# A change to a kernel

A Trainium2 kernel in raw Bass. Each change is traced through the code before it is run; then its result is given, and at the end why.

## The inputs

From the reference program:

~~~python
kernel_name = 'mk_conv_preact_d4_conv_nchw48_r2_64373b'
~~~

The reference program's inputs, by name, type and shape:

~~~text
x: float32 [4, 48, 128, 128]
L0_conv_qkv_w: float32 [144, 48, 1, 1]
L0_conv_dw_w: float32 [144, 1, 3, 3]
L0_conv_proj_w: float32 [48, 48, 1, 1]
L0_conv_temperature: float32 [1, 1, 1]
L1_conv_down_w: float32 [48, 48, 5]
L1_conv_down_b: float32 [48]
L1_conv_right_w: float32 [48, 48, 5]
L1_conv_right_b: float32 [48]
L1_conv_left_w: float32 [48, 48, 5]
L1_conv_left_b: float32 [48]
L2_conv_down_w: float32 [48, 48, 5]
L2_conv_down_b: float32 [48]
L2_conv_right_w: float32 [48, 48, 5]
L2_conv_right_b: float32 [48]
L2_conv_left_w: float32 [48, 48, 5]
L2_conv_left_b: float32 [48]
L3_conv_W1: float32 [48, 16]
L3_conv_b1: float32 [16]
L3_conv_gamma: float32 [8]
L3_conv_beta: float32 [8]
L3_conv_dw_w: float32 [8, 1, 3, 3]
L3_conv_dw_b: float32 [8]
L3_conv_pw_w: float32 [8, 8, 1, 1]
L3_conv_pw_b: float32 [8]
L3_conv_W2: float32 [8, 48]
L3_conv_b2: float32 [48]
~~~

## The kernel

This version passes the check below. Parts that the changes do not touch are left out, as marked.

~~~python
from contextlib import ExitStack
import concourse.bass as bass
from concourse import mybir
ALU = mybir.AluOpType
ACT = mybir.ActivationFunctionType
AX = mybir.AxisListType.X
F32 = mybir.dt.float32
ds = bass.ds
NB, C, H, W = 4, 48, 128, 128
HALF = 64
P = HALF + C
LO, HI = slice(0, C), slice(HALF, P)
K2, J2 = H // 2, W // 2
SUB = K2 * J2
IMG = 2 * SUB
COLS = NB * IMG
BN = 512
NSTAT = IMG // BN
GN_EPS = 1e-5
NORM_FLOOR_SQ = 1e-24
IN_ROWS = 16
IN_COLS = IN_ROWS * W
LOADS = H // IN_ROWS
BLK = 8
NBLK = K2 // BLK
ZSUB = (BLK + 2) * J2
PAIRS = 4 * NBLK
QK = 2 * C
STEPS = H - 1
PASSES = 4
CHUNK = 2048
NCH = COLS // CHUNK
PER = IMG // CHUNK
GAP = 6
HELD = 2 * (K2 // 8) - GAP
TOK = 48
HID = 16
G = HID // 2
TCOLS = H * W * C // 128
TPAIRS = TCOLS // (2 * TOK)
GROUPS = TPAIRS // 4
GW = W + 2
WQ = 16
NQ = W // WQ
LN_EPS = 1e-5
TWO = 2
FOUR = 4
ONE = C
X_STATS = 1 + NB * LOADS
SLOTS = (0, 2, 5, 8, 11, 14)
N_CONST = 10
SAVES = 4
KEPT = 5
WORK = 13488
SLICE = 6
N_GATE = 7 + 2 * G
N_SCAN_DMA = 6 * 2 + 6 * 10
N_BAND = G * 3 * 5
ATT_LINKS = 8
MLP_LINKS = 10
EARLY = (12, 8, 12)
class Chain:
    def __init__(self, eng, sem):
        self.eng, self.sem, self.links, self.turn = eng, sem, 0, None
    def enter(self, turn, rate):
        self.turn, self.rate, self.first = turn, rate, self.links
    def leave(self, turns):
        assert self.links == self.first + self.rate, (self.links - self.first, self.rate)
        self.links, self.turn = self.first + turns * self.rate, None
    def link(self, ins):
        ins.then_inc(self.sem, 1)
        self.links += 1
        self.eng.wait_ge(self.sem, self.links if self.turn is None else self.turn * self.rate + self.links)
def build(nc, x, qkv_t, v_w, dw_t, dw_v, proj_t, temp, scan_w, scan_b,
          w1, b1, gamma, beta, gdw, gdw_b, gpw_t, gpw_b, w2, b2,
          ident_c, group_half_c, group_flat_c, saved, flat, out):
    with ExitStack() as ctx:
        def sb(name, shape):
            return ctx.enter_context(nc.sbuf_tensor(name, shape, F32))
        def sem(name):
            return ctx.enter_context(nc.semaphore(name))
        image = sb("image", [128, COLS])
        identp = sb("identp", [128, 130])
        group_half = sb("group_half", [P, P])
        group_tok = sb("group_tok", [P, 128])
        stats = sb("stats", [128, NB * NSTAT * 6])
        mean_var = sb("mean_var", [128, NB, 2])
        gn_mean = sb("gn_mean", [128, NB])
        gn_off = sb("gn_off", [128, NB])
        gn_sq = sb("gn_sq", [128, NB])
        gn_var = sb("gn_var", [128, NB])
        gn_std = sb("gn_std", [128, NB])
        gn_scale = sb("gn_scale", [128, NB])
        gn_shift = sb("gn_shift", [128, NB])
# ... lines 95 to 103 left out
        def cut(at, dims, parts=128):
            n = 1
            for m in dims:
                n *= m
            v = work[0:parts, at:at + n]
            if len(dims) == 2:
                v = v.rearrange("p (a b) -> p a b", a=dims[0])
            elif len(dims) == 3:
                v = v.rearrange("p (a b c) -> p a b c", a=dims[0], b=dims[1])
            return v
# ... lines 114 to 118 left out
        at = 8 * ZSUB
# ... lines 120 to 147 left out
        at = WORK - KEPT * CHUNK
# ... lines 149 to 155 left out
        at = 1024 + G * GW
# ... lines 157 to 163 left out
        at = WORK - KEPT * CHUNK
        hid_t = cut(at + 2048, [2048])
        dev, dev2, n_t, g_t, chm, spm = (cut(at + i * 1024, [1024]) for i in (0, 1, 4, 5, 6, 7))
# ... lines 167 to 170 left out
        gdw_sb = gates[:, 0:72]
        gam_sb, bet_sb, dwb_sb, pwb_sb, pwr_sb = (gates[:, 72 + 8 * i:80 + 8 * i] for i in range(5))
        band_tmp = [sb(f"band_tmp{i}", [128, 128])[:, :] for i in range(2)]
        pick = band_tmp[0][:, 0:WQ]
        w2r_sb = sb("w2r_sb", [128, TOK])
        b2_col = sb("b2_col", [128, 1])
        b2_tok = sb("b2_tok", [128, 3])
        tok_shift = sb("tok_shift", [128, NB, 3])
        bank = [ctx.enter_context(nc.psum_tensor(f"bank{i}", [128, 512], F32)) for i in range(8)]
        bank_gram, bank_small, bank_wt = bank[2], bank[3], bank[4]
        bank_out = bank[5:7]
        bank_gn = bank[7]
        bank_proj = bank[6:8] + bank[0:2]
        s_const = sem("s_const")
        s_gate_w = sem("s_gate_w")
        s_back_gap = sem("s_back_gap")
        s_gate_zero = sem("s_gate_zero")
        s_gate_const = sem("s_gate_const")
        s_pool = sem("s_pool")
        s_gap = sem("s_gap")
        s_zero = sem("s_zero")
        s_border = sem("s_border")
        s_load = [sem(f"s_load{i}") for i in range(FOUR)]
        s_split = sem("s_split")
        s_stat = sem("s_stat")
        s_dve = sem("s_dve")
        s_gn_v = sem("s_gn_v")
        s_gn_mm = sem("s_gn_mm")
        s_gn_std = sem("s_gn_std")
        s_gn = sem("s_gn")
# ... lines 201 to 227 left out
        s_taken = sem("s_taken")
# ... lines 229 to 247 left out
        s_proj = sem("s_proj")
        s_add = sem("s_add")
# ... lines 250 to 255 left out
        def own_wait(eng, semaphore, value):
            if isinstance(value, int):
                eng.wait_ge(semaphore, value)
                return
            value = eng.compute_val(value)
            eng.wait_ge(s_gap, 2)
            eng.wait_ge(semaphore, value)
        SCANS = [(True, False, 0, False), (False, False, 0, True), (True, True, 1, False), (False, True, 2, False)]
        def line(g, along_w, at):
            return image_l[:, g, at % 2, :, at // 2, :] if along_w else image_l[:, g, at % 2, at // 2, :, :]
        def step_at(forward, n):
            return (n, n + 1) if forward else (STEPS - n, STEPS - 1 - n)
        def piece(buf, t):
            if buf is image:
                g, n = t // NBLK, t % NBLK
                v = image[0:P, g * 2 * IMG:(g + 1) * 2 * IMG].rearrange("p (s n) -> p s n", s=2)
                return v[:, :, n * 2 * BN:(n + 1) * 2 * BN]
            return buf.rearrange("p (s n) -> p s n", s=2)
        def summed(t):
            return piece(image if t < HELD else back[t % GAP], t).rearrange("p s (n b) -> p b s n", b=2)
        def unsaved(eng, layer, t):
            if layer == 0:
                eng.wait_ge(*((s_save, 32) if t < NBLK else (s_raw[t % NBLK // 2], 32)))
            elif t < HELD:
                eng.wait_ge(s_keep[t // NBLK], 32 * (NBLK, HELD - NBLK)[t // NBLK])
        def rows_home(t):
            if t == 0:
                return nat.rearrange("p (b n) -> p b n", b=2)
            g, n = (t - 1) // NBLK, (t - 1) % NBLK
            v = image[0:P, g * 2 * IMG:(g + 1) * 2 * IMG].rearrange("p (b n) -> p b n", b=2)
            return v[:, :, n * 2 * BN:(n + 1) * 2 * BN]
        lines = flat.rearrange("b (c k q w) -> q b c k w", c=C, k=K2, q=2)
        def send_rows(queue, t, parity):
            g, n = t // NBLK, t % NBLK
            for i in range(2):
                queue.dma_start(lines[parity, 2 * g + i, :, n * BLK:(n + 1) * BLK, :],
                                rows_home(t)[(LO, HI)[parity], i, :].rearrange("p (k w) -> p k w", k=BLK))\
                    .then_inc(s_flat[g][i] if n else s_first[g], 16)
        def hidden_views(i):
            return (hid[:, i * 512:(i + 1) * 512].rearrange("p (g t c) -> p t g c", g=4, t=4),
                    bank[2 + i][:, :].rearrange("p (t g c) -> p t g c", t=4, g=4))
        TAPS = [(LO, 0, 0, 1), (LO, 1, 0, 0), (HI, 0, 0, 2), (HI, 1, 0, 1), (LO, 1, 1, 2), (HI, 0, 1, 0)]
        def conv_rows(sub):
            return [(0, 1, -1), (1, 0, 0), (2, 1, 0)] if sub == 0 else [(0, 0, 0), (1, 1, 0), (2, 0, 1)]
        @block.sync
        def _(sp):
            rows = x.rearrange("b c h w -> b c (h w)")
            sp.wait_ge(s_gap, 2)
            with sp.Fori(0, NB) as b:
                with sp.Fori(0, LOADS // FOUR) as q:
                    for m in range(FOUR):
                        sp.wait_ge(s_split, b * LOADS + q * FOUR + m + 1)
                        src = rows[ds(b, 1), :, ds(q * FOUR * IN_COLS + m * IN_COLS, IN_COLS)]
                        sp.dma_start(in_bufs[m % 2][(LO, HI)[m // 2], :],
# ... lines 310 to 317 left out
            for r in range(8):
                sp.dma_start(spread.rearrange("(c r) -> c r", r=8)[:, r:r + 1],
                             b2.rearrange("(c o) -> c o", o=1), allow_slow_non_contiguous=True)                    .then_inc(s_b2_spread, 16)
            for c in range(G):
                gate_consts.append((pwr_sb[c * WQ:(c + 1) * WQ, :], gpw_t[c].partition_broadcast(WQ)))
# ... lines 323 to 330 left out
            for t in range(6):
                for cols in (LO, HI):
                    sp.dma_start(scan_wt[ONE:ONE + 1, t, 1, cols], scan_b[:, t:t + 1].rearrange("c o -> o c"),
                                 allow_slow_non_contiguous=True).then_inc(s_scan_c, 16)
                    n_dma += 1
            for t in range(6):
# ... lines 337 to 357 left out
            def bring(t):
                g, n = t // NBLK, t % NBLK
                for half, rows in enumerate((LO, HI)):
                    src = saved[0][half].rearrange("c (g s n) -> c g s n", g=2, s=2)
                    sp.dma_start(piece(back[t % GAP], t)[rows],
                                 src[:, g, :, n * 2 * BN:(n + 1) * 2 * BN]).then_inc(s_back[t % GAP], 16)
            def save(t, signal):
                g, n = t // NBLK, t % NBLK
                for half, rows in enumerate((LO, HI)):
                    dst = saved[1][half].rearrange("c (g s n) -> c g s n", g=2, s=2)
                    sp.dma_start(dst[:, g, :, n * 2 * BN:(n + 1) * 2 * BN],
                                 piece(image if t < HELD else back[t % GAP], t)[rows]).then_inc(signal, 16)
            for t in range(GAP):
                bring(t)
# ... lines 372 to 381 left out
            def bring_kept(t):
                g, n = t // NBLK, t % NBLK
                for parity, rows in enumerate((LO, HI)):
                    sp.dma_start(kept[t % KEPT][rows, :].rearrange("p (w n) -> p w n", w=2),
                                 halves[:, :, g, parity, n * 2 * BN:(n + 1) * 2 * BN]).then_inc(s_x2[t % KEPT], 16)
            def bring_tokens(b):
                sp.wait_ge(s_taken, (1, 2, 4, 4)[b])
                sp.wait_ge(s_first[b // 2], 64)
                sp.wait_ge(s_flat[b // 2][b % 2], 32 * (NBLK - 1))
                sp.dma_start(toks[:, b, :], flat[b].rearrange("(p n) -> p n", p=128)).then_inc(s_tok[b], 16)
# ... lines 392 to 412 left out
            def residual(b):
                sp.wait_ge(s_xt_p, (b + 1) * GROUPS)
                sp.dma_start(toks[:, b, :].rearrange("p (c w) -> p c w", c=C), grid[b]).then_inc(s_res3[b % 2], 16)
# ... lines 416 to 418 left out
            for b in range(NB):
                if b + 1 < NB:
                    residual(b + 1)
                for f in range(2):
                    sp.wait_ge(s_add, FOUR + (2 * b + f + 1) * NQ)
                    part = slice(f * TOK // 2, (f + 1) * TOK // 2)
                    sp.dma_start(grid_out[b][:, part, :],
# ... lines 426 to 428 left out
        def _(pool):
            pool_chain = Chain(pool, s_pool)
            def ms(v, value):
                pool_chain.link(nc.gpsimd.memset(v, value))
# ... lines 433 to 484 left out
            for t in range(1, 2 * NBLK, 2):
                pool.wait_ge(s_back[t % GAP], 32 * (t // GAP + 1))
                dst = piece(image if t < HELD else back[t % GAP], t)
                nc.gpsimd.tensor_tensor(dst, piece(image, t), piece(back[t % GAP], t), ALU.add).then_inc(s_kept_p, 1)
            pool.wait_ge(s_late, 32 * GAP)
            pool.wait_ge(s_ready, 2 * (NBLK - 1))
            ms(w1_sb, 0.0)
            pool.dma_start(w1_sb[0:TOK, 0:HID], w1).then_inc(s_gate_const, 16)
            pool.dma_start(w1_sb[TOK:2 * TOK, HID:2 * HID], w1).then_inc(s_gate_const, 16)
            pool.dma_start(w1_sb[96:97, 0:HID], b1).then_inc(s_gate_const, 16)
            pool.dma_start(w1_sb[96:97, HID:2 * HID], b1).then_inc(s_gate_const, 16)
            pool.wait_ge(s_band, N_BAND)
            nc.gpsimd.tensor_copy(pick, ident[:, 0:WQ]).then_inc(s_band, 1)
            n = N_BAND + 1
            for c in range(1, G):
                pool.wait_ge(s_band, n)
                nc.gpsimd.tensor_tensor(pick, pick, ident[:, c * WQ:(c + 1) * WQ],
                                        ALU.add).then_inc(s_band, 1)
                n += 1
            pool.wait_ge(s_band, n)
# ... lines 505 to 509 left out
            pool.wait_ge(s_first[0], 64)
            pool.wait_ge(s_taken, 2)
            ms(n_pad, 0.0)
            pool.wait_ge(s_flat[0][1], 32 * (NBLK - 1))
# ... lines 514 to 516 left out
        def _(act):
# ... lines 518 to 525 left out
            def split(c):
                m, b, k0 = c % FOUR, c // LOADS, c % LOADS * BLK
                act.wait_ge(s_load[m], 16 * (c // FOUR + 1))
                for q, lanes, dst in ((1, C, HI), (0, HALF, slice(0, HALF))):
                    at = m // 2 * HALF
                    src = in_bufs[m % 2][at:at + lanes, :].rearrange("p (k s j q) -> p s k j q", k=BLK, s=2, j=J2)
                    last = nc.scalar.copy(image_l[dst, b // 2, :, k0:k0 + BLK, :, b % 2], src[:, :, :, :, q])
                last.then_inc(s_split, 1)
            for c in range(LOADS):
                split(c)
            def deviation(r, c0=0, c1=NB, parts=128):
                act.wait_ge(s_gn_v, 3 * r + 3)
                nc.scalar.activation(gn_std[0:parts, c0:c1], gn_var[0:parts, c0:c1], ACT.Sqrt).then_inc(s_gn_std, 1)
            deviation(0, 0, 1)
            def stage(b, n, m):
# ... lines 541 to 558 left out
            def norms(b):
                act.wait_ge(s_sm_v, 5 * b + 1)
                nc.scalar.activation(col[:, 2:3], col[:, 1:2], ACT.Sqrt).then_inc(s_sm_a, 1)
            def exponentials(b):
                act.wait_ge(s_sm_v, 5 * b + 3)
                nc.scalar.activation(probs, logits, ACT.Exp, bias=col[0:C, 5:6],
                                     accum_out=col[0:C, 6:7]).then_inc(s_sm_a, 1)
            act.wait_ge(s_gn, 1)
            act.wait_ge(s_border, 2)
            for n in range(NBLK):
# ... lines 569 to 573 left out
            deviation(1, 1, NB)
            act.wait_ge(s_gn, 2)
            def attention(b, last=False):
                for n in range(2):
# ... lines 578 to 613 left out
            def normalise(layer, t):
                act.wait_ge(s_gn, 2 * layer + 3 + t // NBLK)
                unsaved(act, layer, t)
                src = summed(t) if layer else piece(image, t).rearrange("p s (n b) -> p b s n", b=2)
                dst = piece(image, t).rearrange("p s (n b) -> p b s n", b=2)
                for i in range(2):
                    b = t // NBLK * 2 + i
                    last = nc.scalar.activation(dst[:, i], src[:, i], ACT.Identity, bias=gn_shift[0:P, b:b + 1],
                                                scale=gn_scale[0:P, b:b + 1])
                return last
# ... lines 624 to 628 left out
            def exchange(along_w, i, n):
                def part(rows, s):
                    v = image_l[rows, :, s, :, ds(i, 1), :] if along_w else image_l[rows, :, s, ds(i, 1), :, :]
                    return v.rearrange("p g k j b -> p g (k j) b")
                own_wait(act, s_swap, n + 1)
                nc.scalar.copy(swap_tmp[HI], part(LO, 1)).then_inc(s_swap, 1)
                own_wait(act, s_swap, n + 2)
                nc.scalar.copy(part(LO, 1), part(HI, 0)).then_inc(s_swap, 1)
                own_wait(act, s_swap, n + 3)
                nc.scalar.copy(part(HI, 0), swap_tmp[HI]).then_inc(s_swap, 1)
# ... lines 639 to 676 left out
            def take_tokens(b, g):
                act.wait_ge(s_xt_p, b * GROUPS + (g + 1))
                if g >= 4 or not isinstance(b, int) or b:
                    act.wait_ge(s_hid, b * 4 + g // 4)
                nc.scalar.copy(x_t[g % 4][0:96, :], bank[g % 2][0:96, :]).then_inc((s_xt_a, s_xt_v)[g % 2], 1)
            def gelu_twice(b):
                for i in range(4):
                    act.wait_ge(s_hid, b * 4 + (i + 1))
                    nc.scalar.activation(hid_t[:, i * 512:(i + 1) * 512], bank[2 + i][:, :], ACT.Gelu).then_inc(s_gelu, 1)
                act.wait_ge(s_gelu, b * 5 + 4)
                nc.scalar.activation(hid_t, hid_t, ACT.Gelu).then_inc(s_gelu, 1)
            def take_turned(b, first, dst):
                for i in range(2):
                    act.wait_ge(s_gt_p, b * 8 + (first + i))
                    nc.scalar.copy(dst[:, i * 512:(i + 1) * 512], bank[i][:, :]).then_inc(s_gt_a, 1)
            def affine(b):
                act.wait_ge(s_tok[b], 16)
                act.wait_ge(s_gn, 7 + b // 2)
                for j in range(3):
                    xn = toks[:, b, j * CHUNK:(j + 1) * CHUNK]
                    last = nc.scalar.activation(xn, xn, ACT.Identity, bias=tok_shift[:, b, j:j + 1],
                                                scale=gn_scale[:, b:b + 1])
                last.then_inc(s_xn, 1)
            def take_hidden(b):
                if b:
                    act.wait_ge(s_gate, 2 * b)
                for i in range(2):
                    act.wait_ge(s_hid_t, b * 4 + (i + 1))
                    nc.scalar.copy(*hidden_views(i)).then_inc(s_hid_a, 1)
            def mlp(b, more, even_more):
                early = EARLY[b] if more else 0
                for g in range(min(early, 6)):
                    take_tokens(b + 1, g)
                act.wait_ge(s_ln, b * 2 + 1)
                nc.scalar.activation(s4, s3, ACT.Sqrt).then_inc(s_ln_a, 1)
                for g in range(6, early):
                    take_tokens(b + 1, g)
                act.wait_ge(s_ln, b * 2 + 2)
                nc.scalar.copy(n_pad[:, :, 1:1 + W].rearrange("p c (q w) -> p q c w", q=NQ),
                               spm.rearrange("p (q c w) -> p q c w", q=NQ, c=G)).then_inc(s_ln_a, 1)
                take_turned(b, 1, n_t)
                for g in range(early, GROUPS if more else 0):
                    take_tokens(b + 1, g)
                take_turned(b, 7, g_t)
                if b == 0:
                    deviation(7, 2, NB, 128)
                if more:
                    gelu_twice(b + 1)
                    take_hidden(b + 1)
                if even_more:
                    affine(b + 2)
            act.wait_ge(s_flat[0][1], 32 * (NBLK - 1))
            for g in range(GROUPS):
                take_tokens(0, g)
            act.wait_ge(s_gate_zero, 4)
            act.wait_ge(s_res, NBLK + 4)
            gelu_twice(0)
            act.wait_ge(s_first[1], 64)
            take_hidden(0)
            affine(1)
# ... lines 737 to 739 left out
        def _(pe):
            mm = nc.tensor.matmul
            def group_sums(r, parts, groups, c0=0, c1=NB, which=(0, 1)):
                for i in which:
                    pe.wait_ge(s_gn_v, 3 * r + 1 + i)
                    mm(bank_gn[0:parts, i * NB + c0:i * NB + c1], groups, (mean_var[:, :, 0], gn_sq[:, :])[i][0:parts, c0:c1],
                       start=True, stop=True).then_inc(s_gn_mm, 1)
            pe.wait_ge(s_const, 16 * N_CONST)
            group_sums(0, P, group_half[:, :], 0, 1)
# ... lines 749 to 771 left out
                def gram_pair(i):
                    pe.wait_ge(s_qk_sb, pairs + (i + 1 + TWO))
                    if i == 0:
                        gram_free()
                    for c in range(4):
                        v = qk_sb[i % 2][:, c * QK:(c + 1) * QK]
                        last = mm(bank_gram[0:QK, 0:QK], v, v, start=(i == 0 and c == 0),
                                  stop=(i == PAIRS - 1 and c == 3))
                    last.then_inc(s_gram, 1)
# ... lines 781 to 787 left out
            def key_norms(b):
                own_wait(pe, s_sm_v, 5 * b + 2)
                mm(bank_small[0:C, 0:C], ones, gram_d[:, C:QK], start=True, stop=True).then_inc(s_sm_t, 1)
            def mixing(b):
                own_wait(pe, s_sm_v, 5 * b + 4)
                mm(bank_small[0:C, 64:64 + C], probs_n, proj_sb, start=True, stop=True).then_inc(s_sm_t, 1)
            def tap_weights(b):
                if not isinstance(b, int) or b == 0:
                    pe.wait_ge(s_wts, 2)
                pe.wait_ge(s_sm_v, 5 * b + 5)
                for t in range(9):
                    last = mm(bank_wt[0:P, t * C:(t + 1) * C], v_taps[:, t, :], mix_t, start=True, stop=True)
                last.then_inc(s_sm_t, 1)
# ... lines 801 to 822 left out
            def next_query_keys(b):
                query_keys(b * 2 * NBLK + NBLK, b * PAIRS + PAIRS,
                           {SLOTS[2] - 1: lambda: key_norms(b), SLOTS[4] - 1: lambda: mixing(b),
                            SLOTS[5] - 1: lambda: tap_weights(b)},
                           lambda: pe.wait_ge(s_sm_v, 5 * b + 1),
                           b * 4 * NBLK)
# ... lines 829 to 838 left out
            def step(layer, done, scan, n):
                forward, along_w, kind, _ = SCANS[scan]
                at, _ = step_at(forward, n)
                wt = scan_wt[:, 3 * layer + kind]
                if scan == 0 and at and at % 16 == 0:
                    pe.wait_ge(s_ready, layer * (NBLK - 1) + at // 16)
                for g in range(2):
                    pe.wait_ge(s_state[g], done + (layer * (PASSES * STEPS + 1) + 1))
                    src = line(g, along_w, at)
                    dst = bank[g][0:P, 0:2 * J2].rearrange("p (j b) -> p j b", b=2)
                    mm(dst, wt[:, 1], src, start=True, stop=False)
                    mm(dst[:, 1:J2, :], wt[:, 0], src[:, 0:J2 - 1, :], start=False, stop=False)
                    mm(dst[:, 0:J2 - 1, :], wt[:, 2], src[:, 1:J2, :], start=False, stop=True).then_inc(s_prod[g], 1)
            for layer in range(2):
                if layer:
                    group_sums(2 * layer + 2, P, group_half[:, :], 0, 2)
                group_sums(2 * layer + 3, P, group_half[:, :], 2, NB)
                if layer == 0:
                    pe.wait_ge(s_scan_c, 16 * N_SCAN_DMA)
                for scan in range(PASSES):
                    if scan == 2:
                        pe.wait_ge(s_swap, (2 * layer + 1) * 3 * K2 + 1)
                    for n in range(STEPS):
                        step(layer, scan * STEPS + n, scan, n)
            def token_sums(r, c0, c1):
                pe.wait_ge(s_gn_v, 3 * r + 1)
                mm(bank_gn[0:P, c0:c1], group_half[:, :], mean_var[0:P, c0:c1, 0], start=True, stop=True)
                mm(bank_gn[:, 2 * NB + c0:2 * NB + c1], group_tok[:, :], mean_var[0:P, c0:c1, 0],
                   start=True, stop=True).then_inc(s_gn_mm, 1)
                pe.wait_ge(s_gn_v, 3 * r + 2)
                mm(bank_gn[:, NB + c0:NB + c1], group_tok[:, :], gn_sq[0:P, c0:c1], start=True, stop=True).then_inc(s_gn_mm, 1)
            token_sums(6, 0, 2)
            pe.wait_ge(s_gate_const, 16 * 4)
            pe.wait_ge(s_gate_zero, 4)
            def tokens(b, g0, g1, after=True):
                def turn_tokens(g):
                    if g >= 2:
                        pe.wait_ge((s_xt_a, s_xt_v)[g % 2], b * (GROUPS // 2) + g // 2)
                    for t in range(4):
                        o = (4 * g + t) * 2 * TOK
                        last = nc.tensor.transpose(bank[g % 2][0:2 * TOK, t * 128:(t + 1) * 128],
                                                   toks[:, b, o:o + 2 * TOK], ident)
                    last.then_inc(s_xt_p, 1)
                def hidden(quad):
                    for sem_xt in (s_xt_a, s_xt_v):
                        pe.wait_ge(sem_xt, b * (GROUPS // 2) + (2 * quad + 2))
                    if after and quad % 2 == 0:
                        pe.wait_ge((s_hid_a, s_hid_v)[quad // 2], b * 2)
                    for m in range(4):
                        lanes = slice(m * 2 * HID, (m + 1) * 2 * HID)
                        last = mm(bank[2 + quad][lanes, :], w1_sb, x_t[m][0:97, :], start=True, stop=True)
                    last.then_inc(s_hid, 1)
# ... lines 891 to 895 left out
            def turn_hidden(b):
                pe.wait_ge(s_gelu, b * 5 + 5)
                for i in range(4):
                    for t in range(4):
                        o = i * 512 + t * 128
                        last = nc.tensor.transpose(bank[2 + i][:, t * 128:(t + 1) * 128], hid_t[:, o:o + 128], ident)
                    last.then_inc(s_hid_t, 1)
            def mlp(b, more):
                if more:
                    pe.wait_ge(s_xn, b + 2)
                    pe.wait_ge(s_add, b * 2 * NQ + FOUR)
                    tokens(b + 1, 0, EARLY[b])
                pe.wait_ge(s_ln, b * 2 + 2)
                for q in range(NQ):
                    last = nc.tensor.transpose(bank[q // 4][:, q % 4 * 128:(q % 4 + 1) * 128],
                                               spm[:, q * 128:(q + 1) * 128], ident)
                    if q % 4 == 3:
                        last.then_inc(s_gt_p, 1)
                pe.wait_ge(s_add, b * 2 * NQ + FOUR)
                pe.wait_ge(s_ln_a, b * 2 + 2)
                for c in range(G):
# ... lines 917 to 926 left out
                    if q % 4 == 3:
                        last.then_inc(s_gt_p, 1)
                if more:
                    pe.wait_ge(s_pw_used, b * 2 + 2)
                    tokens(b + 1, EARLY[b], GROUPS)
                for q in range(NQ):
                    if q % 4 == 0:
                        pe.wait_ge(s_gate, b * 2 + (q // 4 + 1))
                    last = nc.tensor.transpose(bank[q // 4][:, q % 4 * 128:(q % 4 + 1) * 128],
                                               chm[:, q * 128:(q + 1) * 128], ident)
                    if q % 4 == 3:
                        last.then_inc(s_gt_p, 1)
                if b == 0:
                    token_sums(7, 2, NB)
                    pe.wait_ge(s_gn, 8)
                for f in range(2):
                    for q in range(NQ):
                        if q in (0, 2) and f == 0:
                            pe.wait_ge(s_gt_a, b * 4 + (q // 2 + 3))
                        pe.wait_ge(s_add, b * 2 * NQ + (f * NQ + q + 1))
                        mm(bank_proj[q % 4][:, 0:TOK // 2 * WQ], g_t[:, q * 128:(q + 1) * 128],
                           w2_k[:, f * TOK // 2:(f + 1) * TOK // 2, :].rearrange("p a b -> p (a b)"),
                           start=True, stop=True).then_inc(s_proj, 1)
                        if more and f == 1 and q == 3:
                            turn_hidden(b + 1)
            pe.wait_ge(s_xn, 1)
            tokens(0, 0, GROUPS, False)
            pe.wait_ge(s_band, N_BAND + G + 1)
            turn_hidden(0)
            for b in range(NB):
                mlp(b, b + 1 < NB)
        @block.vector
        def _(dve):
            chain = Chain(dve, s_dve)
            link = chain.link
            v = nc.vector
            stat6 = stats[:, :].rearrange("p (b n) -> p b n", b=NB)
            def take_stats(parts, b, c, src):
                dst = stat6[0:parts, ds(b, 1), ds(c * 6, 6)].rearrange("p b n -> p (b n)")
                return v.bn_stats(dst, src)
            def group_norm(r, parts, n_stat, c0=0, c1=NB, which=(0, 1, 2)):
                with_ones, to_tokens = 2 <= r < 6, r >= 6
                p, c = slice(0, parts), slice(c0, c1)
                q = slice(0, 128) if to_tokens else p
                if 0 in which:
                    for b in range(c0, c1):
                        last = v.bn_aggr(mean_var[p, b, :], stat6[p, b, 0:6 * n_stat])
                    if to_tokens:
                        link(last)
                        last = v.tensor_scalar(mean_var[p, c, 0], mean_var[p, c, 0], b2_col[p, :], None, ALU.subtract)
                    last.then_inc(s_gn_v, 1)
                if 1 in which:
                    dve.wait_ge(s_gn_mm, 2 * r + 1)
                    link(v.tensor_copy(gn_mean[p, c], bank_gn[p, c]))
                    link(v.tensor_tensor(gn_off[p, c], mean_var[p, c, 0], gn_mean[p, c], ALU.subtract))
                    link(v.tensor_tensor(gn_sq[p, c], gn_off[p, c], gn_off[p, c], ALU.mult))
                    v.tensor_tensor(gn_sq[p, c], gn_sq[p, c], mean_var[p, c, 1], ALU.add).then_inc(s_gn_v, 1)
                if 2 in which:
                    dve.wait_ge(s_gn_mm, 2 * r + 2)
                    v.tensor_scalar(gn_var[q, c], bank_gn[q, NB + c0:NB + c1], GN_EPS, None, ALU.add).then_inc(s_gn_v, 1)
                    dve.wait_ge(s_gn_std, r + 1)
                    link(v.reciprocal(gn_scale[q, c], gn_std[q, c]))
                    if to_tokens:
                        link(v.scalar_tensor_tensor(out=gn_shift[:, c], in0=bank_gn[:, 2 * NB + c0:2 * NB + c1],
                                                    scalar=-1.0, in1=gn_scale[:, c], op0=ALU.mult, op1=ALU.mult))
                        for b in range(c0, c1):
                            last = v.scalar_tensor_tensor(out=tok_shift[:, b, :], in0=b2_tok[:, :],
                                                          scalar=gn_scale[:, b:b + 1],
                                                          in1=gn_shift[:, b:b + 1].to_broadcast([128, 3]),
                                                          op0=ALU.mult, op1=ALU.add)
                        last.then_inc(s_gn, 1)
                    elif with_ones:
                        link(v.tensor_scalar(gn_scale[p, c], gn_scale[p, c], live_row[:, :], None, ALU.mult))
                        link(v.scalar_tensor_tensor(out=gn_shift[p, c], in0=gn_mean[p, c], scalar=-1.0,
                                                    in1=gn_scale[p, c], op0=ALU.mult, op1=ALU.mult))
                        v.tensor_scalar(gn_shift[p, c], gn_shift[p, c], one_row, None, ALU.add).then_inc(s_gn, 1)
                    else:
                        v.scalar_tensor_tensor(out=gn_shift[p, c], in0=gn_mean[p, c], scalar=-1.0, in1=gn_scale[p, c],
                                               op0=ALU.mult, op1=ALU.mult).then_inc(s_gn, 1)
                    dve.wait_ge(s_gn, r + 1)
            v.memset(b2_col[:, :], 0.0).then_inc(s_b2_zero, 1)
            v.memset(bank_out[0][:, :], 0.0)
            v.memset(bank_out[1][:, :], 0.0)
            v.memset(gn_std[:, :], 1.0)
            v.memset(gn_var[:, :], 1.0).then_inc(s_stat, 1)
            dve.wait_ge(s_const, 16 * N_CONST)
            link(v.tensor_scalar(live_row[:, :], one_row, -1.0, 1.0, ALU.mult, ALU.add))
# ... lines 1014 to 1024 left out
            def x_stats(c):
                dve.wait_ge(s_split, c + 1 + FOUR)
                for s in range(2):
                    at = s * SUB + c % LOADS * BN
                    b = c // LOADS
                    last = take_stats(P, b, c % LOADS * 2 + s, image_n[:, b // 2, b % 2, at:at + BN])
                last.then_inc(s_stat, 1)
# ... lines 1032 to 1039 left out
            def take_pair(pairs, i):
                dve.wait_ge(s_qk, pairs + (i + 1 + 4))
                dve.wait_ge(s_gram, pairs + (i + 1))
                v.tensor_copy(qk_sb[i % 2], bank[i % 2][:, 0:4 * QK]).then_inc(s_qk_sb, 1)
            def softmax_step(b, t):
                if t == 0:
# ... lines 1046 to 1077 left out
            def pack(stages, n, sides=(0, 1)):
                dve.wait_ge(s_stage, stages + (n + 1))
                for side in sides:
                    src = (HI, LO)[side]
                    rows = blk_n[n % 2][src, :].rearrange("p (s n) -> p s n", s=2)
                    v.tensor_copy(blk_2[n % 2][HI, side], rows[:, :, J2:(BLK + 1) * J2])
                    v.tensor_copy(blk_2[n % 2][LO, side, 0], rows[:, 1, 0:BLK * J2])
                    last = v.tensor_copy(blk_2[n % 2][LO, side, 1], rows[:, 0, J2:(BLK + 1) * J2])
                    last.then_inc(s_pack, 1)
            def add_block(b, n, staged, between=None):
                for sub in range(2):
                    dve.wait_ge(s_conv, b * 2 * NBLK + 2 * n + (2 * NBLK + sub + 1))
                    if staged is not None:
                        dve.wait_ge(s_stage, staged)
                    dst = image_n[:, b // 2, b % 2, ds(sub * SUB + n * BN, BN)]
                    v.tensor_tensor(dst, dst, bank_out[sub][0:P, :], ALU.add).then_inc(s_x1, 1)
                    dve.wait_ge(s_x1, b * 2 * NBLK + 2 * n + (sub + 1 + TWO))
                    last = take_stats(P, b, 2 * n + sub, dst)
                    if between and sub == 0:
                        between()
                return last
# ... lines 1099 to 1106 left out
            def take_all(b):
                for i in range(PAIRS):
                    take_pair(b * PAIRS + PAIRS, i)
                    if i % 4 in (1, 2) and i // 4 < NBLK - 1:
                        pack(b * 2 * NBLK + NBLK, i // 4 + 1, (i % 4 - 1,))
                    if i == PAIRS - 3:
                        pack(b * 2 * NBLK + 2 * NBLK, 0)
                    if i in SLOTS:
                        softmax_step(b, SLOTS.index(i))
# ... lines 1116 to 1139 left out
            def step(layer, done, scan, n):
                forward, along_w, kind, ahead = SCANS[scan]
                _, at = step_at(forward, n)
                src = (at - 1) % H if ahead else at
                if scan == 0 and at % 16 == 0:
                    dve.wait_ge(s_ready, layer * (NBLK - 1) + at // 16)
                for g in range(2):
                    dve.wait_ge(s_prod[g], done + (layer * PASSES * STEPS + 1))
                    prod = bank[g][0:P, 0:2 * J2].rearrange("p (j b) -> p j b", b=2)
                    v.tensor_tensor(line(g, along_w, at), prod, line(g, along_w, src), ALU.add).then_inc(s_state[g], 1)
            for layer in range(2):
                if layer:
                    def sums(t):
                        dve.wait_ge((s_kept_v, s_kept_p)[t % 2], t // 2 + 1)
                        for i in range(2):
                            for q in range(2):
                                last = take_stats(P, t // NBLK * 2 + i, t % NBLK * 2 + q, summed(t)[:, i, q])
                        return last
                    for t in range(0, 2 * NBLK, 2):
                        dve.wait_ge(s_back[t % GAP], 32 * (t // GAP + 1))
                        dst = piece(image if t < HELD else back[t % GAP], t)
                        v.tensor_tensor(dst, piece(image, t), piece(back[t % GAP], t), ALU.add).then_inc(s_kept_v, 1)
                        if t % NBLK:
                            sums(t - 1)
# ... lines 1164 to 1184 left out
            def relayout(t):
                g, n = t // NBLK, t % NBLK
                dve.wait_ge(s_x2[t % KEPT], 32 * (t // KEPT + 1))
                if t:
                    dve.wait_ge(s_res, t)
                state = image[0:P, g * 2 * IMG:(g + 1) * 2 * IMG].rearrange("p (w n) -> p w n", w=2)
                state = state[:, :, n * 2 * BN:(n + 1) * 2 * BN].rearrange("p w (n b) -> p b w n", b=2)
                o = rows_home(t).rearrange("p b (n w) -> p b w n", w=2)
                x2 = kept[t % KEPT].rearrange("p (w n b) -> p b w n", w=2, b=2)
                for i in range(2):
                    last = v.scalar_tensor_tensor(out=o[:, i], in0=state[:, i], scalar=b2_col[0:P, :], in1=x2[:, i],
                                                  op0=ALU.add, op1=ALU.add)
                last.then_inc(s_res, 1)
            def rows_stats(t, images=(0, 1)):
                g, n = t // NBLK, t % NBLK
                dve.wait_ge(s_res, t + 1)
                for i in images:
                    for h in range(2):
                        last = take_stats(P, 2 * g + i, 2 * n + h, rows_home(t)[:, i, h * BN:(h + 1) * BN])
                return last
# ... lines 1205 to 1210 left out
            for i in range(2):
                for t in range(NBLK):
                    last = rows_stats(t, (i,))
                last.then_inc(s_taken, 1)
            dve.wait_ge(s_taken, 2)
            group_norm(6, P, NSTAT, 0, 2)
            per_w = [128, W, G]
# ... lines 1218 to 1223 left out
            def affine(b):
                for j in range(3):
                    xn = toks[:, b, j * CHUNK:(j + 1) * CHUNK]
                    last = v.tensor_scalar(xn, xn, gn_scale[:, b:b + 1], tok_shift[:, b, j:j + 1], ALU.mult, ALU.add)
                last.then_inc(s_xn, 1)
            def take_hidden(b):
                for k in range(2, 4):
                    dve.wait_ge(s_hid_t, b * 4 + (k + 1))
                    v.tensor_copy(*hidden_views(k)).then_inc(s_hid_v, 1)
            def row_norm(b, i):
# ... lines 1234 to 1239 left out
                elif i == 1:
                    link(v.tensor_tensor(dev2, dev, dev, ALU.mult))
                    link(v.tensor_reduce(s2, dev2_v, AX, ALU.add))
                    v.tensor_scalar(s3, s2, 1.0 / G, LN_EPS, ALU.mult, ALU.add).then_inc(s_ln, 1)
                elif i == 2:
                    dve.wait_ge(s_ln_a, 2 * b + 1)
                    link(v.reciprocal(s5, s4))
                    link(v.tensor_tensor(dev2_v, dev_v, s5.unsqueeze(2).to_broadcast(per_w), ALU.mult))
                elif i == 3:
                    link(v.tensor_tensor(dev2_v, dev2_v, gam_sb.unsqueeze(1).to_broadcast(per_w), ALU.mult))
                    v.tensor_tensor(spm_v.rearrange("p q c w -> p q w c"),
                                    dev2.rearrange("p (q w f) -> p q w f", q=NQ, f=G),
                                    bet_sb.unsqueeze(1).unsqueeze(1).to_broadcast([128, NQ, WQ, G]),
                                    ALU.add).then_inc(s_ln, 1)
            def mlp(b, more, behind=None):
                for i in range(4):
                    row_norm(b, i)
                    if behind and i == 1:
                        behind(NBLK + 3)
                for t in range(4, NBLK if behind else 0):
                    last = behind(NBLK + t)
                    if t == NBLK - 1:
                        last.then_inc(s_taken, 2)
                x1_v = x1.rearrange("p (q w) c -> p q c w", q=NQ)
                for i in range(2):
                    c4 = [128, NQ, 4, WQ]
                    part = spm_v[:, :, 4 * i:4 * i + 4, :]
                    dve.wait_ge(s_gt_p, 8 * b + (3 + i))
                    link(v.tensor_tensor(part, bank[6 + i][:, :].rearrange("p (c q w) -> p q c w", c=4, q=NQ),
                                         dwb_sb[:, 4 * i:4 * i + 4].unsqueeze(1).unsqueeze(3).to_broadcast(c4),
                                         ALU.add))
                    link(v.tensor_tensor(part, part, x1_v[:, :, 4 * i:4 * i + 4, :], ALU.mult))
                for i in range(2):
                    q4 = [128, 4, G, WQ]
                    part = chm_v[:, 4 * i:4 * i + 4]
                    dve.wait_ge(s_gt_p, 8 * b + (5 + i))
                    v.tensor_tensor(part, bank[i][:, :].rearrange("p (q c w) -> p q c w", q=4, c=G),
                                    pwb_sb.unsqueeze(1).unsqueeze(3).to_broadcast(q4), ALU.add).then_inc(s_pw_used, 1)
                    dve.wait_ge(s_pw_used, 2 * b + (i + 1))
                    v.tensor_tensor(part, part, spm_v[:, 4 * i:4 * i + 4], ALU.mult).then_inc(s_gate, 1)
                if b == 0:
                    dve.wait_ge(s_taken, 4)
                    group_norm(7, P, NSTAT, 2, NB)
                dve.wait_ge(s_res3[b % 2], 16 * (b // 2 + 1))
                for f in range(2):
                    for q in range(NQ):
                        dve.wait_ge(s_proj, b * 2 * NQ + (f * NQ + q + 1))
                        dst = toks[:, ds(b, 1), :].rearrange("p b (c w) -> p (b c) w", c=C)
                        dst = dst[:, f * TOK // 2:(f + 1) * TOK // 2, q * WQ:(q + 1) * WQ]
                        v.tensor_tensor(dst, dst, bank_proj[q % 4][:, 0:TOK // 2 * WQ].rearrange("p (c w) -> p c w", w=WQ),
                                        ALU.add).then_inc(s_add, 1)
                        if more and f == 1 and q == 5:
                            take_hidden(b + 1)
            relayout(NBLK)
            relayout(NBLK + 1)
            dve.wait_ge(s_tok[0], 16)
            affine(0)
            for t in range(NBLK + 2, 2 * NBLK):
                relayout(t)
            for t in range(3):
                last = rows_stats(NBLK + t)
            link(last)
            dve.wait_ge(s_gate_zero, 4)
            dve.wait_ge(s_gate_w, 16 * N_GATE)
# ... lines 1304 to 1308 left out
def kernel(**inputs):
# ... lines 1310 to 1339 left out
    aps = {k: nc.dram_tensor(f"in_{k}", t.shape, F32, kind="ExternalInput").ap() for k, t in arrays.items()}
    saved = [nc.dram_tensor(f"saved{i}", (2, C, COLS), F32).ap() for i in range(2)]
    flat = nc.dram_tensor("flat_rows", (NB, C * H * W), F32).ap()
    out = nc.dram_tensor("out_0", (NB, C, H, W), F32, kind="ExternalOutput").ap()
# ... lines 1344 to 1347 left out
~~~

## The check

Each version is built for the chip and then run in the instruction-level simulator with its race detector on. The run must end, and the outputs must be finite and agree with the reference within bounds. A version can fail by a data race, a semaphore race, a deadlock, NaN or inf, wrong values, a read of memory that it has not written, or a refusal by the build. The simulator fills memory that was never written with NaN and refuses most reads of bytes that still belong to an earlier tile.

## Change 1, to the kernel above

~~~diff
--- before.py
+++ after.py
@@ -180,7 +180,7 @@
         bank_gram, bank_small, bank_wt = bank[2], bank[3], bank[4]
         bank_out = bank[5:7]
         bank_gn = bank[7]
-        bank_proj = bank[6:8] + bank[0:2]
+        bank_proj = [(bank[6], bank[0], bank[1])] + [(bank[6], bank[7], bank[0], bank[1])] * (NB - 1)
         s_const = sem("s_const")
         s_gate_w = sem("s_gate_w")
         s_back_gap = sem("s_back_gap")
@@ -718,10 +718,11 @@
                 for g in range(early, GROUPS if more else 0):
                     take_tokens(b + 1, g)
                 take_turned(b, 7, g_t)
+                if more:
+                    gelu_twice(b + 1)
                 if b == 0:
                     deviation(7, 2, NB, 128)
                 if more:
-                    gelu_twice(b + 1)
                     take_hidden(b + 1)
                 if even_more:
                     affine(b + 2)
@@ -860,13 +861,16 @@
                         pe.wait_ge(s_swap, (2 * layer + 1) * 3 * K2 + 1)
                     for n in range(STEPS):
                         step(layer, scan * STEPS + n, scan, n)
-            def token_sums(r, c0, c1):
-                pe.wait_ge(s_gn_v, 3 * r + 1)
-                mm(bank_gn[0:P, c0:c1], group_half[:, :], mean_var[0:P, c0:c1, 0], start=True, stop=True)
-                mm(bank_gn[:, 2 * NB + c0:2 * NB + c1], group_tok[:, :], mean_var[0:P, c0:c1, 0],
-                   start=True, stop=True).then_inc(s_gn_mm, 1)
-                pe.wait_ge(s_gn_v, 3 * r + 2)
-                mm(bank_gn[:, NB + c0:NB + c1], group_tok[:, :], gn_sq[0:P, c0:c1], start=True, stop=True).then_inc(s_gn_mm, 1)
+            def token_sums(r, c0, c1, which=(0, 1)):
+                if 0 in which:
+                    pe.wait_ge(s_gn_v, 3 * r + 1)
+                    mm(bank_gn[0:P, c0:c1], group_half[:, :], mean_var[0:P, c0:c1, 0], start=True, stop=True)
+                    mm(bank_gn[:, 2 * NB + c0:2 * NB + c1], group_tok[:, :], mean_var[0:P, c0:c1, 0],
+                       start=True, stop=True).then_inc(s_gn_mm, 1)
+                if 1 in which:
+                    pe.wait_ge(s_gn_v, 3 * r + 2)
+                    mm(bank_gn[:, NB + c0:NB + c1], group_tok[:, :], gn_sq[0:P, c0:c1],
+                       start=True, stop=True).then_inc(s_gn_mm, 1)
             token_sums(6, 0, 2)
             pe.wait_ge(s_gate_const, 16 * 4)
             pe.wait_ge(s_gate_zero, 4)
@@ -936,17 +940,17 @@
                                                chm[:, q * 128:(q + 1) * 128], ident)
                     if q % 4 == 3:
                         last.then_inc(s_gt_p, 1)
-                if b == 0:
-                    token_sums(7, 2, NB)
-                    pe.wait_ge(s_gn, 8)
                 for f in range(2):
                     for q in range(NQ):
                         if q in (0, 2) and f == 0:
                             pe.wait_ge(s_gt_a, b * 4 + (q // 2 + 3))
-                        pe.wait_ge(s_add, b * 2 * NQ + (f * NQ + q + 1))
-                        mm(bank_proj[q % 4][:, 0:TOK // 2 * WQ], g_t[:, q * 128:(q + 1) * 128],
+                        n = f * NQ + q
+                        pe.wait_ge(s_add, b * 2 * NQ + n + 1 + FOUR - len(bank_proj[b]))
+                        mm(bank_proj[b][n % len(bank_proj[b])][:, 0:TOK // 2 * WQ], g_t[:, q * 128:(q + 1) * 128],
                            w2_k[:, f * TOK // 2:(f + 1) * TOK // 2, :].rearrange("p a b -> p (a b)"),
                            start=True, stop=True).then_inc(s_proj, 1)
+                        if b == 0 and f == 0 and q in (1, 4):
+                            token_sums(7, 2, NB, (q // 4,))
                         if more and f == 1 and q == 3:
                             turn_hidden(b + 1)
             pe.wait_ge(s_xn, 1)
@@ -977,7 +981,7 @@
                     last.then_inc(s_gn_v, 1)
                 if 1 in which:
                     dve.wait_ge(s_gn_mm, 2 * r + 1)
-                    link(v.tensor_copy(gn_mean[p, c], bank_gn[p, c]))
+                    link(v.tensor_copy(gn_mean[p, c], bank_gn[p, c0:c1]))
                     link(v.tensor_tensor(gn_off[p, c], mean_var[p, c, 0], gn_mean[p, c], ALU.subtract))
                     link(v.tensor_tensor(gn_sq[p, c], gn_off[p, c], gn_off[p, c], ALU.mult))
                     v.tensor_tensor(gn_sq[p, c], gn_sq[p, c], mean_var[p, c, 1], ALU.add).then_inc(s_gn_v, 1)
@@ -1260,6 +1264,9 @@
                     last = behind(NBLK + t)
                     if t == NBLK - 1:
                         last.then_inc(s_taken, 2)
+                if b == 0:
+                    dve.wait_ge(s_taken, 4)
+                    group_norm(7, P, NSTAT, 2, NB, (0,))
                 x1_v = x1.rearrange("p (q w) c -> p q c w", q=NQ)
                 for i in range(2):
                     c4 = [128, NQ, 4, WQ]
@@ -1277,17 +1284,17 @@
                                     pwb_sb.unsqueeze(1).unsqueeze(3).to_broadcast(q4), ALU.add).then_inc(s_pw_used, 1)
                     dve.wait_ge(s_pw_used, 2 * b + (i + 1))
                     v.tensor_tensor(part, part, spm_v[:, 4 * i:4 * i + 4], ALU.mult).then_inc(s_gate, 1)
-                if b == 0:
-                    dve.wait_ge(s_taken, 4)
-                    group_norm(7, P, NSTAT, 2, NB)
                 dve.wait_ge(s_res3[b % 2], 16 * (b // 2 + 1))
                 for f in range(2):
                     for q in range(NQ):
                         dve.wait_ge(s_proj, b * 2 * NQ + (f * NQ + q + 1))
                         dst = toks[:, ds(b, 1), :].rearrange("p b (c w) -> p (b c) w", c=C)
                         dst = dst[:, f * TOK // 2:(f + 1) * TOK // 2, q * WQ:(q + 1) * WQ]
-                        v.tensor_tensor(dst, dst, bank_proj[q % 4][:, 0:TOK // 2 * WQ].rearrange("p (c w) -> p c w", w=WQ),
+                        proj = bank_proj[b][(f * NQ + q) % len(bank_proj[b])][:, 0:TOK // 2 * WQ]
+                        v.tensor_tensor(dst, dst, proj.rearrange("p (c w) -> p c w", w=WQ),
                                         ALU.add).then_inc(s_add, 1)
+                        if b == 0 and (f, q) in ((0, 3), (1, 0)):
+                            group_norm(7, P, NSTAT, 2, NB, (f + 1,))
                         if more and f == 1 and q == 5:
                             take_hidden(b + 1)
             relayout(NBLK)
~~~

### Trace

1. The hunks in order.
 - `bank_proj`: for b=0 the banks are (6, 0, 1); for b=1..3 they are (6, 7, 0, 1).
 - Act `mlp`: `gelu_twice(b + 1)` now precedes `deviation(7, ...)`. It touches `hid_t`, banks 2..5 and `s_gelu`.
 - PE `token_sums` gains `which`, which splits its two halves (bank 7, `s_gn_v`, `s_gn_mm`).
 - PE projection: the `token_sums(7)` block and `pe.wait_ge(s_gn, 8)` leave the front. The `s_add` threshold and the bank index change, and the halves of `token_sums` follow q=1 and q=4 of f=0.
 - DVE `group_norm`: `bank_gn[p, c]` becomes `bank_gn[p, c0:c1]`.
 - DVE `mlp`: part 0 moves ahead of the gate arithmetic. Parts 1 and 2 follow adds (0,3) and (1,0), and the adds use the new bank index.

2. Indexing of `bank_proj`. Each entry is a tuple of PSUM tensors, and `[(…3)] + [(…4)] * (NB - 1)` has 4 entries. PE uses `for b in range(NB)`. The DVE call of `mlp` is left out, but its body indexes `s_res3[b % 2]`, a Python list, so b is an integer there too. Both engines compute (f*8+q) % len, so they agree. The width is 24*16=384 columns, inside one bank.

3. Reuse threshold. `s_add` carries an offset of FOUR, as the output wait `FOUR + (2 * b + f + 1) * NQ` shows; its source is not printed. For b=0 the wait is n+1+4-3 = n+2.
 - n=0 asks 2, which the offset 4 covers.
 - n=3 asks 5, one add done: add 0 has read bank 6, and bank 6 is the target.
 - n=8 asks 10, six adds, so add 5 has read bank 1 (8%3=2 and 5%3=2).
 - n=15 asks 17, 13 adds: add 12 has read bank 6.
 - For b≥1 the wait is b*16+n+1 as before, with four banks. The change from three to four banks between b=0 and b=1 passes `pe.wait_ge(s_add, b * 2 * NQ + FOUR)` = 20 at the start of `mlp(1)`, so all sixteen adds are done.

4. Does the earlier arrival at banks 0 and 1 overtake Act? In b=0, n=1 writes bank 0 and n=2 writes bank 1, one matmul sooner than before. Act copies bank 0 then bank 1 in `take_turned(b, 7, g_t)`, raising `s_gt_a` to 3 and 4. PE waits for 3 at q=0 and for 4 at q=2. Bank 0 is thus read before n=1, and bank 1 before n=2. Columns of `g_t` for q=0..3 come from the first copy, and for q=4..7 from the second. Both waits fall in time.

5. Bank 7 on its way in. Its last use before `token_sums(7)` is the band result, read by DVE as `bank[6 + i]`. Those reads precede the `s_gate` increments, and PE waits for `s_gate` 1 and 2 before the `chm` transposes. The b=0 projection never names bank 7, so nothing overwrites the statistics between the halves.

6. Counts for round 7. Before it, `s_gn_v` is 21, `s_gn_mm` 14, `s_gn_std` 7 and `s_gn` 7.
 - DVE part 0: `s_gn_v` 22, before the gates.
 - PE after n=1: waits 22, writes columns 2:4 and 10:12 of bank 7, `s_gn_mm` 15. The first of the two matmuls carries no increment, but the Trainium skill's TensorE page says matmuls complete in program order.
 - DVE after add 3: waits 15, copies `bank_gn[p, 2:4]` (the same slice as before), fills `gn_sq`, `s_gn_v` 23.
 - PE after n=4: waits 23, writes columns 6:8, `s_gn_mm` 16.
 - DVE after add 8: waits 16, writes `gn_var`, `s_gn_v` 24.
 - Act `deviation(7)`: waits 24, raises `s_gn_std` to 8.
 - DVE finishes with `s_gn` 8. Each part runs once, and all counts meet their waits.

7. Bank conflict on bank 7? The Trainium skill's PSUM page makes any two engines on one bank and quadrant at once an error. DVE reads bank 7 in part 1 only after `s_gn_mm` 15, and PE writes it next only after `s_gn_v` 23, posted behind the linked `tensor_copy`. Part 2 reads it after 16, while PE works on n=9 onward in banks 6, 0, 1, and on banks 2..5 in `turn_hidden(1)`. The next band write sits behind `s_add` 20, and those adds follow part 2 on DVE, whose reads end in linked instructions. No overlap is left.

8. Written bits. The second half uses `start=True` in bank 7 while columns 10:12 still await a read. By the PSUM page only the bits are cleared, and the data remain. No non-start matmul follows there, so `gn_shift` reads good values.

9. Does the removed `pe.wait_ge(s_gn, 8)` guard anything else? It kept bank 7 from projection n=1, and that use is gone for b=0. Image 2's scaled tokens are guarded separately: Act `affine(2)` waits `s_gn` 8, then PE waits `s_xn` 3.

10. Can a circle form?
 - PE stops after n=4 for 23, which needs adds 0..3; projections 0..3 are already issued, and n=3 needs only add 0.
 - DVE stops after add 8 for 16, raised by PE after n=4, then for Act.
 - Act reaches `deviation(7)` after `gelu_twice(1)`, which waits `s_hid` 5..8. PE posts those in `tokens(1, ...)` before the projection.
 - PE `turn_hidden(1)` after n=11 waits `s_gelu` 10, already reachable. Act `take_hidden(1)`, which depends on it, comes after the deviation. DVE `take_hidden(1)` follows add 13, with projections through n=11 independent of it and the rest fed by adds.
 The order runs forward.

11. Is `gelu_twice(1)` too early for its memory? `hid_t` is at+2048..4096, disjoint from `g_t`, `chm` and `spm`. PE's `turn_hidden(0)` precedes `tokens(1)` in matmul order, so `s_hid` 5 shows its reads done. Banks 2..5 were freed through the `s_hid_a`/`s_hid_v` waits inside `hidden`. The kept piece under `hid_t` was released by `s_res` 12 before `gelu_twice(0)`.

12. Part 0's inputs. `last.then_inc(s_taken, 2)` on the final `behind` comes just before `dve.wait_ge(s_taken, 4)`, so the stats of images 2 and 3 are complete. `mean_var` columns 2:4 have no pending reader. `gn_scale`, `gn_shift` and `tok_shift` for 2:4 are disjoint from column 1, which Act's `affine(1)` reads. `gn_mean` and `gn_sq` see no other writer between parts, as the adds touch only `toks`.

13. Weighing. The riskiest access is the b=0 projection n=1 into bank 0, closed by `pe.wait_ge(s_gt_a, b * 4 + (q // 2 + 3))` at q=0. Next is bank 7 held across the projections, closed by its absence from `bank_proj[0]` and by the `s_add` 20 wait. Left-out lines leave a small residue. The forecast is a pass.

Verdict before the run: it passes the check (chance of passing: 92 in 100).

### Result

The version passed the check. It also gave the right result on a Trainium2 chip.

## Why change 1 passed

A near version failed with a data race:

~~~text
PsumBankConflict: PSUM bank conflict (core 0): DVE READ(bank7) and the earlier PE WRITE(bank7) both use PSUM bank 7, partitions 0-31, and nothing orders them: the earlier instruction is PE instruction #9071 and engine DVE is only synchronized with PE instructions through #9069.
Prior Instruction I-13978 :  PE Matmult out=[dt.float32@bank7_set+394:[[512, 128], [1, 2]]] in=[dt.float32@mean_var_set+4:[[8, 112], [2, 2]], dt.float32@group_tok_set:[[128, 112], [1, 128]]] start_tensor_calc=True stop_tensor_calc=True tile_size=(128, 128) tile_position=(0, 0)  update:S[s_gn_mm]++1
[cut]
~~~

From that version to this one (the hunks that bear on the fault; 3 others are left out):

~~~diff
--- before.py
+++ after.py
@@ -181,5 +181,5 @@
         bank_out = bank[5:7]
         bank_gn = bank[7]
-        bank_proj = bank[6:8] + bank[0:2]
+        bank_proj = [(bank[6], bank[0], bank[1])] + [(bank[6], bank[7], bank[0], bank[1])] * (NB - 1)
         s_const = sem("s_const")
         s_gate_w = sem("s_gate_w")
@@ -863,13 +863,12 @@
                         step(layer, scan * STEPS + n, scan, n)
             def token_sums(r, c0, c1, which=(0, 1)):
-                at = TOK // 2 * WQ * (r - 6)
                 if 0 in which:
                     pe.wait_ge(s_gn_v, 3 * r + 1)
-                    mm(bank_gn[0:P, at + c0:at + c1], group_half[:, :], mean_var[0:P, c0:c1, 0], start=True, stop=True)
-                    mm(bank_gn[:, at + 2 * NB + c0:at + 2 * NB + c1], group_tok[:, :], mean_var[0:P, c0:c1, 0],
+                    mm(bank_gn[0:P, c0:c1], group_half[:, :], mean_var[0:P, c0:c1, 0], start=True, stop=True)
+                    mm(bank_gn[:, 2 * NB + c0:2 * NB + c1], group_tok[:, :], mean_var[0:P, c0:c1, 0],
                        start=True, stop=True).then_inc(s_gn_mm, 1)
                 if 1 in which:
                     pe.wait_ge(s_gn_v, 3 * r + 2)
-                    mm(bank_gn[:, at + NB + c0:at + NB + c1], group_tok[:, :], gn_sq[0:P, c0:c1],
+                    mm(bank_gn[:, NB + c0:NB + c1], group_tok[:, :], gn_sq[0:P, c0:c1],
                        start=True, stop=True).then_inc(s_gn_mm, 1)
             token_sums(6, 0, 2)
@@ -946,6 +945,7 @@
                         if q in (0, 2) and f == 0:
                             pe.wait_ge(s_gt_a, b * 4 + (q // 2 + 3))
-                        pe.wait_ge(s_add, b * 2 * NQ + (f * NQ + q + 1))
-                        mm(bank_proj[q % 4][:, 0:TOK // 2 * WQ], g_t[:, q * 128:(q + 1) * 128],
+                        n = f * NQ + q
+                        pe.wait_ge(s_add, b * 2 * NQ + n + 1 + FOUR - len(bank_proj[b]))
+                        mm(bank_proj[b][n % len(bank_proj[b])][:, 0:TOK // 2 * WQ], g_t[:, q * 128:(q + 1) * 128],
                            w2_k[:, f * TOK // 2:(f + 1) * TOK // 2, :].rearrange("p a b -> p (a b)"),
                            start=True, stop=True).then_inc(s_proj, 1)
@@ -1292,5 +1291,6 @@
                         dst = toks[:, ds(b, 1), :].rearrange("p b (c w) -> p (b c) w", c=C)
                         dst = dst[:, f * TOK // 2:(f + 1) * TOK // 2, q * WQ:(q + 1) * WQ]
-                        v.tensor_tensor(dst, dst, bank_proj[q % 4][:, 0:TOK // 2 * WQ].rearrange("p (c w) -> p c w", w=WQ),
+                        proj = bank_proj[b][(f * NQ + q) % len(bank_proj[b])][:, 0:TOK // 2 * WQ]
+                        v.tensor_tensor(dst, dst, proj.rearrange("p (c w) -> p c w", w=WQ),
                                         ALU.add).then_inc(s_add, 1)
                         if b == 0 and (f, q) in ((0, 3), (1, 0)):
~~~

The rule, from the Trainium skill's PSUM page and the message alike, is that two engines must not touch one PSUM bank and quadrant unordered, even at different columns. The change puts `token_sums(7, 2, NB, (q // 4,))` among the b=0 projections, so the easiest break is bank 7 serving both.

The near version kept `bank_proj = bank[6:8] + bank[0:2]`, so projection n=1 wrote bank 7. Its statistics sat at column 384 onward; the printed write, `bank7_set+394`, is 384+8+2, the `group_tok` matmul of the first half. Two matmuls, the `group_half` one and this one, follow n=1, which fits #9071 against a DVE synchronized through #9069. The reader is likely add n=1, which waits only for `s_proj` 2. Separate columns did not help.

Here `(bank[6], bank[0], bank[1])` removes bank 7 from every b=0 projection and add, and the threshold `n + 1 + FOUR - len(bank_proj[b])` asks one add more for the shorter rotation. The remaining bank 7 accesses are ordered by `s_gn_mm` 15 and 16 and `s_gn_v` 23, and mlp(1) waits for `s_add` 20. In the kernel before the change, both halves and `pe.wait_ge(s_gn, 8)` stood before all projections. This version passed in the simulator and gave the right result on the chip; the near version on a chip is not run.

The trace in hindsight. Steps 5 and 7 decided it: bank 7 is absent from the b=0 projections, and its statistics traffic is ordered by 15, 23, 16 and the later 20. Recounted, step 3's thresholds 2, 5, 10 and 17 and step 6's counts hold. Step 11 rests on a left-out line for the placement of the kept pieces; `s_res` 12 is right if piece 1 lies under `hid_t`. Step 5 rests on the partly unseen band lines, and step 3 on an unprinted source for the offset of four. The pass settles these doubts for the simulator, and the chip run gave right values. Step 13 put the bank 0 write first and bank 7 second; the near version broke at bank 7.

To carry over. When small matmuls are moved into a loop that rotates through PSUM banks, check that their bank is absent from the rotation for that trip, since separate columns of one bank do not keep two engines apart, and recompute the reuse threshold for the shorter rotation.
